# A change to a kernel

A Trainium2 kernel in raw Bass. Each change is traced through the code before it is run; then its result is given, and at the end why.

## The inputs

The reference program's inputs, by name, type and shape:

~~~text
x: float32 [4, 32, 128, 128]
L0_conv_norm1_w: float32 [1]
L0_conv_norm1_b: float32 [1]
L0_conv_Kcw: float32 [1, 32, 32, 17, 2]
L0_conv_Ksw: float32 [32, 1]
L0_conv_Qcw: float32 [1, 32, 32, 17, 2]
L0_conv_Qsw: float32 [32, 1]
L0_conv_Vcw: float32 [1, 32, 32, 17, 2]
L0_conv_Vsw: float32 [32, 1]
L0_conv_Pcw: float32 [32, 1, 64, 33, 2]
L0_conv_Psw: float32 [1, 32]
L0_conv_attn_w: float32 [1]
L0_conv_attn_b: float32 [1]
L0_conv_norm2_w: float32 [1]
L0_conv_norm2_b: float32 [1]
L0_conv_m0cw: float32 [1, 1, 64, 33, 2]
L0_conv_m0sw: float32 [1, 1]
L0_conv_m1cw: float32 [1, 1, 64, 33, 2]
L0_conv_m1sw: float32 [1, 1]
L0_conv_mon_w: float32 [1]
L0_conv_mon_b: float32 [1]
L1_attn_Wq: float32 [128, 128]
L1_attn_Wk: float32 [128, 128]
L1_attn_Wv: float32 [128, 128]
L1_ffn_gate_w: float32 [64, 128]
L1_ffn_gate_b: float32 [64]
L1_ffn_weight1: float32 [64, 129, 512]
L1_ffn_weight2: float32 [64, 513, 128]
~~~

## The kernel

This version passes the check below. Parts that the changes do not touch are left out, as marked.

~~~python
import numpy as np
import concourse.bass as bass
from concourse import mybir
from collections import defaultdict
from contextlib import ExitStack
F32 = mybir.dt.float32
F16 = mybir.dt.float16
BF16 = mybir.dt.bfloat16
ALU = mybir.AluOpType
ACT = mybir.ActivationFunctionType
AX = mybir.AxisListType
B, T, H, W = 4, 32, 128, 128
N = B * T
# ... lines 14 to 29 left out
NT = T
D = W
EX, HID, TOPK = 64, 512, 8
EG = 4
NEG = -1e30
SCALE = float(D) ** -0.5
# ... lines 36 to 41 stand in the diff
    return g * (g + 1)
def attention_plan():
    chunks, first, last = defaultdict(list), {}, {}
    s = left = UB * B
    for b in reversed(range(B)):
        for g in reversed(range(8)):
            due = UB * b + first_unit(g) - 3
# ... lines 49 to 56 left out
                    chunks[s].insert(0, (b, g, t, k))
                    left -= w
            first[b, g] = s
# ... lines 60 to 70 stand in the diff
                want.append((UB * b + first_unit(g + 2), UB * b + first_unit(g + 1) + 2, ("out", b, g, h), None))
    s = min(w[1] for w in want)
    while want:
        able = [w for w in want if w[1] <= s and (w[3] is None or w[3] in made)]
        if able:
            job = min(able)
            want.remove(job)
# ... lines 78 to 82 left out
CONST_LAYOUT = [("ident", 128), ("ones", 128), ("group", 128), ("mask", 128), ("fh", 66), ("fwr", 132), ("fwi", 132),
                ("ih", 128), ("iw", 128)]
def shape_constants():
# ... lines 86 to 89 left out
    c["ident"] = np.eye(128)
# ... lines 91 to 108 left out
        self.eng, self.sem, self.base, self.n = eng, sem, 0, 0
    def later(self, ins):
        self.n += 1
        ins.then_inc(self.sem, 1)
        self.eng.wait_ge(self.sem, self.base + self.n)
def conv_attn_hybrid(nc, io, out):
    with ExitStack() as ctx:
# ... lines 116 to 118 left out
        def sem(name):
            if name not in sems:
                sems[name] = ctx.enter_context(nc.semaphore(name))
            return sems[name]
        CW = sum(w for _, w in CONST_LAYOUT)
        U = sb("U", [128, N, W])
        V = sb("V", [128, 128 * 128])
        A = sb("A", [128, 2 * KX, N])
# ... lines 127 to 129 left out
        ST = sb("ST", [128, N, 6])
        MI = sb("MI", [128, 2128])
        PS = ctx.enter_context(nc.psum_tensor("PS", [128, 8, 512], F32))
# ... lines 133 to 138 left out
        ident, ones = cst["ident"], cst["ones"]
# ... lines 140 to 142 left out
        Af = A[:].rearrange("p k n -> p (k n)")
        Vn = V[:].rearrange("p (n w) -> p n w", w=W)
# ... lines 145 to 163 left out
        Pbt, Mt = (ST[:].rearrange("p n k -> p (n k)")[:, 128 * i:128 * i + 128] for i in range(2))
        rmx = mi(NH)
        lay = mi(8)
        WS = mi(8 * 128).rearrange("p (k n) -> p k n", k=8)
# ... lines 168 to 172 left out
        XET = Uf[:, 5376:9600].rearrange("p (k n) -> p k n", n=N)
# ... lines 174 to 179 left out
        YB = Uf[:, 0:8448].rearrange("p (c b k m) -> p c b k m", c=2, b=B, k=3)
        XR = Af.rearrange("p (c b k m) -> p c b k m", c=2, b=B, k=3)
# ... lines 182 to 184 left out
        WN = MI[:, 4 * KX:6 * KX].rearrange("p (l x) -> p l x", l=2)
        wrow = MI[0:1, 624:880].rearrange("p (l k c) -> p l k c", l=2, c=2)
        AM = Af.rearrange("p (c x n) -> p c x n", c=2, n=N)
        dc_part, image_var, image_rstd, image_diag = WS[:, 2, :], WS[:, 3, :], WS[:, 6, :], WS[:, 7, :]
        MV = WS[:, 0:2, :].rearrange("p k n -> p (k n)")
        root_args = [rc[:, 0:4], istat[:, 2:3], WS[:, 3, :], WS[:, 5, :], image_var, image_var, WS[:, 3, :]]
        XS = Af[:, 0:M]
        WP = V[0:NH, 0:2 * M].rearrange("p (k x c) -> p k x c", k=KY, c=2)
        QKV = V[0:NH, 4224:7488].rearrange("p (w k x c) -> p w k x c", w=3, k=LK, c=2)
        P3 = V[0:NH, 7488:13824].rearrange("p (k m) -> p k m", k=3)
        CR = V[0:NH, 13824:14368]
        CI = V[0:NH, 14368:14912]
        T1 = V[0:NH, 14912:15456]
        T2 = V[0:NH, 15456:16000]
# ... lines 199 to 206 stand in the diff
        ident16, mask16 = (WS[:, 4, 64 * i:64 * i + 64].bitcast(BF16) for i in range(2))
        identh = WS[:, 5, 0:64].bitcast(F16)
        AF = [Af, Z[:].rearrange("p c m -> p (c m)")]
# ... lines 210 to 217 left out
        tka, tkb = AF[1][:, 5360:5488], AF[1][:, 5488:5616]
# ... lines 219 to 223 left out
        WN3 = AF[1][:, 4480:4864].rearrange("p (c h) -> p c h", c=3)
        bmax = AF[1][:, 4864:4880]
        gmx = AF[1][:, 4884:4892].rearrange("p (q k) -> p q k", q=2)
        tkr = AF[1][:, 4896:5024]
        tkn = AF[1][:, 5024:5152]
        gwT = AF[1][:, 5152:5216]
        gwn = AF[1][0:EX, 5216:5344]
        gbs = AF[1][:, 5344:5345]
        top8 = AF[1][:, 5352:5360]
        stf = ST[:].rearrange("p n k -> p (n k)")
        poolT = stf[:, 0:EX * B + 28]
        b2n = AF[1][:, 5616:5744]
        outE = AF[1][:, 5744:6256].rearrange("p (q b o) -> p q b o", q=2, b=2)
        NF2, NTR, NIM = 11, 17, 32
        BY_DVE = {g for g in range(NTR) if g % 8 == 7}
        def rows_by(layer, k):
            by = lambda l, i: "i1_dve" if i % 5 in ((1, 3) if l == 1 else (2,)) else "i1_sc"
            mine = by(layer, k)
            return mine, sum(by(l, i) == mine for l in range(1, layer + 1) for i in range(NIM if l < layer else k + 1))
        NU = UB * B
        jobs, chunks = attention_plan()
        slots = range(min(jobs), max(jobs) + 4)
        row = [jobs[s] for s in slots if s in jobs]
        turn = {j: n for n, j in enumerate(row)}
        chunk_no = {c: n for n, c in enumerate(c for s in slots for c in chunks[s])}
        kind_no = {j: sum(i[0] == j[0] for i in row[:n]) for n, j in enumerate(row)}
        group_no = {(b, g): 8 * b + g for b in range(B) for g in range(8)}
        units = [(b, g, j) for b in range(B) for g in range(8) for j in range(2 * g + 2)]
        def key_tiles(u):
            b, g, j = units[u]
            at, out = 0, []
            for k in (2 * j, 2 * j + 1):
                q = 128 * max(0, k - 4 * g)
                out.append((k, q, at, 512 - q))
                at += 512 - q
            return out
# ... lines 260 to 268 stand in the diff
        MN = AF[1][:, 0:TOK].rearrange("p (t e) -> p t e", e=2 * EX)
        VG = V[:].rearrange("p (c k x) -> p c k x", c=4, k=2)
        W1B = VG[:, :, 0, :].rearrange("p c (e h) -> p c e h", e=EG)
        W2B = VG[:, :, 1, :].rearrange("p c (e k o) -> p c e k o", e=EG, k=4)
        B1T = MI[:, 0:EX * 4].rearrange("p (e k) -> p e k", k=4)
        HB = WS[:, 2, :].rearrange("p (c x) -> p c x", c=2)
        HG = [WS[:, 3, 0:96], WS[:, 6, 0:96]]
        OT = WS[:, 4:6, :].rearrange("p k n -> p (k n)").rearrange("p (b e) -> p b e", b=B)
        HP = [DB[:, 0, :], DB[:, 1, :]]
        RB = [DB[:, 2, 0:D], DB[:, 2, D:2 * D]]
        NG = EX // EG
        def sync_l1(sp):
# ... lines 281 to 283 left out
            for g in range(NG):
# ... lines 285 to 288 left out
                e = slice(EG * g, EG * g + EG)
# ... lines 290 to 292 left out
            for s in range(8):
                sp.wait_ge(sem("fin_ready"), 4 * s + 4)
                for b in range(2 * (s // 4), 2 * (s // 4) + 2):
                    i = T * b + 8 * (s % 4)
                    sp.dma_start(out_nat[:, i:i + 8, :], U[:, i:i + 8, :]).then_inc(sem("out_done"), 16)
# ... lines 298 to 307 stand in the diff
                if n:
                    before = row[n - 1]
                    done = {"kt": "kt_ev", "qp": "ql_ev", "m": "ml_ev", "out": "os_ev"}[before[0]]
                    pe.wait_ge(sem(done), kind_no[before] + 1)
            def turn_tokens(job):
                _, b, a, i = job
                pe.wait_ge(sem("tl_ready"), 8 * b + 2 * a + 2)
                for t in range(8):
                    mm = pe.transpose(PS[:, 7, :].bitcast(F16)[:, 128 * t:128 * t + 128], XHL[b % 2][i][:, 8 * a + t, :], identh)
                mm.then_inc(sem("kt_mm"), 1)
            def project(job):
                _, b, n, _ = job
                t = slice(512 * n, 512 * n + 512)
                pe.wait_ge(sem("kt_ev"), 8 * b + 2 * (n // 2) + 2)
                pe.matmul(PS[:, 7, :], AHL[0], KHL[b % 2][0][:, t], start=True, stop=False)
                pe.matmul(PS[:, 7, :], AHL[0], KHL[b % 2][1][:, t], start=False, stop=False)
                pe.matmul(PS[:, 7, :], AHL[1], KHL[b % 2][0][:, t], start=False, stop=True).then_inc(sem("qp_mm"), 1)
            def turn_maxima(job):
                _, b, g, _ = job
                pe.wait_ge(sem("mr_ready"), group_no[b, g] + 1)
                for t in range(4):
                    mm = pe.matmul(PS[0:1, 7, 128 * t:128 * t + 128], mr[:, g % 2, t:t + 1], ident, start=True, stop=True)
# ... lines 330 to 338 left out
                pe.wait_ge(sem("ql_ev"), 8 * b + g + 1)
# ... lines 340 to 350 left out
            def scores(u, i):
# ... lines 352 to 359 left out
                ks, qs = slice(128 * k, 128 * k + 128), slice(512 * g + q, 512 * g + 512)
# ... lines 361 to 449 left out
            def turn_hidden(g):
# ... lines 451 to 453 left out
                for k in range(4):
                    mm = pe.transpose(PS[:, 2 + g % 2, 128 * k:128 * k + 128], HP[g % 2][:, k:HID:4], ident)
# ... lines 456 to 465 left out
            def turn_result(g):
# ... lines 467 to 469 left out
                pe.transpose(PS[:, 6 + g % 2, 0:128], RB[g % 2], ident).then_inc(sem("rt_mm"), 1)
# ... lines 471 to 480 left out
            for q in range(2):
                mm = pe.transpose(PS[:, 4, 128 * q:128 * q + 128], OT[:, 2 * q:2 * q + 2, :].rearrange("p b e -> p (b e)"), ident)
            mm.then_inc(sem("oe_mm"), 1)
            pe.wait_ge(sem("oe_ready"), 1)
            for g in range(8 * B):
                q, t = g // 16, 2 * (g % 16)
                if g >= 4:
                    pe.wait_ge(sem("fin_ready"), g - 3)
                for j in range(2):
# ... lines 490 to 501 stand in the diff
                    ins = pool.tensor_scalar(x[:, t, :], U[:, n, :], tka[:, n:n + 1], tkb[:, n:n + 1], ALU.mult, ALU.add)
                pool_steps.later(ins)
                pool_steps.later(pool.memset(x[:, :, 0:1], 32.0 * KUP))
                pool.tensor_copy(XHL[b % 2][0][:, 4 * c:4 * c + 4, :], x).then_inc(sem("xh_pool"), 1)
            def add_out(job):
# ... lines 507 to 513 left out
                pool_steps.later(ins)
                u = U[:, NT * b + 4 * g + 2 * h:NT * b + 4 * g + 2 * h + 2, :]
                pool.tensor_tensor(u, u, x, ALU.add).then_inc(sem("or_ready"), 1)
            for s in slots:
                for b in range(B):
                    for c in range(8):
                        if prep_slot(b, c) == s and (b or c % 2):
# ... lines 521 to 533 stand in the diff
            def exponentials(u):
                w = width(u)
                s = PSf[:, 1024 * (u % 2):1024 * (u % 2) + w]
# ... lines 537 to 539 left out
                act.activation(EX32[u % 2][:, 0:w], s, ACT.Exp, scale=SCALE / (QUP * KUP), bias=pb).then_inc(sem("ex_ev"), 1)
                if u >= 3:
                    act.wait_ge(sem("pv_mm"), u - 2)
                act.activation(EHI[u % 3][:, 0:w], s, ACT.Exp, scale=SCALE / (QUP * KUP), bias=pb).then_inc(sem("hi_ev"), 1)
# ... lines 544 to 550 left out
            for s in slots:
# ... lines 552 to 555 left out
                if s in jobs:
                    kind, b, x, y = job = jobs[s]
                    if kind == "kt":
                        act.wait_ge(sem("kt_mm"), kind_no[job] + 1)
                        act.activation(KHL[b % 2][y][:, 1024 * x:1024 * x + 1024], PS[:, 7, :].bitcast(F16), ACT.Copy).then_inc(sem("kt_ev"), 1)
                    elif kind == "qp":
                        act.wait_ge(sem("qp_mm"), kind_no[job] + 1)
                        act.activation(QHL[b % 2][0][:, 512 * x:512 * x + 512], PS[:, 7, :], ACT.Copy, scale=QUP / (AUP * KUP)).then_inc(sem("qh_ev"), 1)
                    elif kind == "m":
                        act.wait_ge(sem("m_mm"), kind_no[job] + 1)
                        act.activation(QHL[b % 2][0][0:1, 512 * x:512 * x + 512], PS[0:1, 7, :], ACT.Copy, scale=-1.0 / (32.0 * KUP)).then_inc(sem("mh_ev"), 1)
# ... lines 567 to 569 left out
                        if n >= 2:
                            act.wait_ge(sem("or_ready"), n - 1)
                        act.activation(OTM[n % 2], PS[:, 7, :].rearrange("p (j d) -> p j d", j=2)[:, :, 0:130], ACT.Copy).then_inc(sem("os_ev"), 1)
# ... lines 573 to 579 stand in the diff
                for j in range(i, i + 4):
                    ins = act.activation(U[:, j, :], U[:, j, :], ACT.Identity, scale=tkr[:, j:j + 1], bias=tkn[:, j:j + 1])
                ins.then_inc(sem("xn_ready1"), 1)
            def gate_exp(q):
                act.wait_ge(sem("gm_ready"), q + 1)
                act.activation(LG[q], LG[q], ACT.Exp, bias=gmx[:, q, 0:1], accum_out=gmx[:, q, 1:2]).then_inc(sem("gexp_ready"), 1)
# ... lines 586 to 614 left out
        def fold_weights(dve, later):
            dve.wait_ge(sem("l1w_in"), 16 * 8)
            later(dve.tensor_copy(w0, WN3[:, :, 0]))
            for i in range(3):
# ... lines 619 to 624 stand in the diff
            dve.tensor_copy(WV[:, 0:128], PS[:, 1, 128:256])
            dve.memset(WV[:, 129:130], 0.0)
            dve.tensor_scalar(WV[:, 128:129], ident[:, 0:1], 1.0 / 32.0, None, ALU.mult)
            dve.tensor_copy(gwT, PS[:, 1, 384:384 + EX])
            dve.tensor_copy(identh, ident)
            dve.tensor_copy(ident16, ident)
# ... lines 631 to 648 stand in the diff
            dve.wait_ge(sem("norm_ready"), 1)
            def normalize(b, c):
                x = stage(b, c).rearrange("p (t d) -> p t d", d=D)
                for t in range(4):
                    n = NT * b + 4 * c + t
                    ins = dve.tensor_scalar(x[:, t, :], U[:, n, :], tka[:, n:n + 1], tkb[:, n:n + 1], ALU.mult, ALU.add)
                later(ins)
                dve.memset(x[:, :, 0:1], 32.0 * KUP).then_inc(sem("xn_dve"), 1)
            def split_low(b, c):
# ... lines 658 to 664 left out
                dve.tensor_tensor(lo, x, hi, ALU.subtract).then_inc(sem("tl_ready"), 1)
# ... lines 666 to 684 left out
            def finish_job(job):
                kind, b, x, y = job
                t = slice(512 * x, 512 * x + 512)
                if kind == "qp":
                    dve.wait_ge(sem("qh_ev"), kind_no[job] + 1)
                    dve.scalar_tensor_tensor(QHL[b % 2][1][:, t], PS[:, 7, :], QUP / (AUP * KUP), QHL[b % 2][0][:, t], ALU.mult, ALU.subtract).then_inc(sem("ql_ev"), 1)
                elif kind == "m":
                    dve.wait_ge(sem("mh_ev"), kind_no[job] + 1)
                    dve.scalar_tensor_tensor(QHL[b % 2][1][0:1, t], PS[0:1, 7, :], -1.0 / (32.0 * KUP), QHL[b % 2][0][0:1, t], ALU.mult, ALU.subtract).then_inc(sem("ml_ev"), 1)
                elif kind == "out":
                    n = kind_no[job]
                    dve.wait_ge(sem("os_ev"), n + 1)
                    dve.reciprocal(rd[:, n % 2, :], OTM[n % 2][:, :, 128]).then_inc(sem("rd_ready"), 1)
            def out_stats(job):
                _, b, g, h = job
                dve.wait_ge(sem("or_ready"), kind_no[job] + 1)
                for n in range(NT * b + 4 * g + 2 * h, NT * b + 4 * g + 2 * h + 2):
                    ins = dve.bn_stats(ST[:, n, :], U[:, n, :])
                return ins
            normalize(0, 0)
            for s in slots:
# ... lines 706 to 713 left out
                for b in range(B):
                    for c in range(8):
                        if prep_slot(b, c) + (1 if b else 0) == s:
                            if b == 0 and c in (2, 4, 6):
                                normalize(0, c)
# ... lines 719 to 727 stand in the diff
                for j in range(i, i + 4):
                    ins = dve.tensor_scalar(U[:, j, :], U[:, j, :], tkr[:, j:j + 1], tkn[:, j:j + 1], ALU.mult, ALU.add)
# ... lines 730 to 739 left out
            def pooled(q):
                return dve.tensor_copy(poolT[:, 0:EX * B].rearrange("p (e b) -> p e b", b=B)[:, :, 2 * q:2 * q + 2],
# ... lines 742 to 755 left out
            dve.memset(poolT[:, EX * B:], 0.0)
            for q in range(2):
                dve.wait_ge(sem("gexp_ready"), q + 1)
                later(dve.reciprocal(gmx[:, q, 2:3], gmx[:, q, 1:2]))
# ... lines 760 to 773 left out
            def take_hidden(g):
# ... lines 775 to 777 left out
                dve.tensor_tensor(HB[:, g % 2, :].rearrange("p (e k b) -> p e k b", e=EG, k=4),
                                  PS[:, 2 + g % 2, :].rearrange("p (k e r b) -> p r e k b", k=4, e=EG, b=B)[:, 0],
                                  B1T[:, EG * g:EG * g + EG, :].unsqueeze(3).broadcast_to([128, EG, 4, B]), ALU.add).then_inc(sem("h_ev"), 1)
# ... lines 781 to 785 left out
            def place_result(g):
                dve.wait_ge(sem("rt_mm"), g + 1)
                dve.tensor_copy(OT[:, :, EG * g:EG * g + EG], PS[:, 6 + g % 2, 0:128].rearrange("p (e r b) -> p r b e", e=EG, b=B)[:, 0]).then_inc(sem("ot_ev"), 1)
# ... lines 789 to 835 left out
        def forward_evacs(eng, layer, mmsem, scale):
# ... lines 837 to 853 left out
        def _(sp):
# ... lines 855 to 857 left out
            sp.dma_start(V[0:NH, 0:2 * M], io["L0_conv_Pcw"].rearrange("n o k x c -> n (o k x c)")).then_inc(sem("w_in"), 16)
# ... lines 859 to 880 left out
            for i in range(4):
                sp.dma_start(V[:, 4096 * i:4096 * (i + 1)], x_img[:, 4096 * i:4096 * (i + 1)]).then_inc(sem("xi_in"), 16)
# ... lines 883 to 914 left out
            for i, n in enumerate("qkv"):
                sp.dma_start(WN3[:, i, :], io[f"L1_attn_W{n}"]).then_inc(sem("l1w_in"), 16)
            sp.dma_start(gwn, io["L1_ffn_gate_w"]).then_inc(sem("l1w_in"), 16)
            for h in range(2):
                sp.dma_start(b2n[EX * h:EX * h + EX], io["L1_ffn_weight2"][:, HID, :]).then_inc(sem("l1w_in"), 16)
            for b2 in range(2):
                sp.dma_start(gbs[EX * b2:EX * b2 + EX], io["L1_ffn_gate_b"].unsqueeze(1)).then_inc(sem("l1w_in"), 16)
# ... lines 922 to 928 left out
        def _(pool):
            pool_steps = Steps(pool, sem("pool_step"))
            pool.wait_ge(sem("src_ready"), NIM // 2)
            pool.wait_ge(sem("src_odd"), NIM // 2)
            for i in range(N):
                ins = pool.tensor_scalar(U[:, i, :], U[:, i, :], WS[:, 4, i:i + 1], WS[:, 5, i:i + 1], ALU.mult, ALU.add)
            ins.then_inc(sem("a_kept"), 1)
            pool.wait_ge(sem("a_kept"), 1)
            for k in range(16):
                pool.wait_ge(sem(f"xr_in{k % 3}"), 16 * (k // 3 + 1))
                u = U[:, 8 * k:8 * k + 8, :]
# ... lines 940 to 952 stand in the diff
            pe.wait_ge(sem("consts_in"), 16)
            def half_forward(layer, k, src, bank_evac):
# ... lines 955 to 970 left out
            def weighted_modes(layer):
# ... lines 972 to 977 left out
                for g in range(NTR):
                    if g >= 4:
                        pe.wait_ge(sem("am_ev"), NTR * (layer - 1) + g - 3)
                    for x in range(2 * g, min(2 * g + 2, KX)):
                        for c in range(2):
                            mm = pe.matmul(PS[:, g % 4, 256 * (x % 2) + 128 * c:256 * (x % 2) + 128 * c + 128], Zk[:, c:c + 2, :, x], ident,
# ... lines 984 to 992 left out
            def plain_modes(layer):
                pe.wait_ge(sem("z_ready"), layer + 1)
                for g in range(NTR):
                    if g >= 4:
                        emptied(pe, "tr_ev", g - 4, layer, NTR)
                    for i in range(4 * g, min(4 * g + 4, 2 * KX)):
                        c, kx = divmod(i, KX)
                        mm = pe.matmul(PS[:, g % 4, 128 * (i % 4):128 * (i % 4) + 128], Zk[:, c:c + 2, :, kx], ident,
# ... lines 1001 to 1003 left out
            def inverse(layer):
# ... lines 1005 to 1028 left out
                    mm.then_inc(sem("i2_mm"), 1)
                rows(0)
                for k in range(NIM):
# ... lines 1032 to 1037 stand in the diff
                for q in range(2):
                    half_forward(0, 2 * c + q, lambda j: XN[:, c % 3, 4 * q + j, :], "f1_ev")
                pe.wait_ge(sem("xsq"), c + 1)
# ... lines 1041 to 1044 left out
            for c, src in enumerate((CR, CI)):
                for k in range(NLC):
                    w = min(128, ML - 128 * k)
                    mm = pe.transpose(PS[0:w, 5, 160 * c + 32 * k:160 * c + 32 * k + 32], src[:, 128 * k:128 * k + w], ident[0:NH, 0:NH])
# ... lines 1049 to 1054 left out
            pe.transpose(PS[:, 7, 0:128], SG[:, 6, :], ident)
            pe.transpose(PS[:, 7, 128:256], SG[:, 7, :], ident).then_inc(sem("once_mm"), 1)
            forward(0, "f2_mm_x")
            pe.wait_ge(sem("once_dve"), MADE["xe"])
            for g in range(9):
                if g >= 3:
                    pe.wait_ge(sem("xet_ev"), g - 2)
                for k in range(4 * g, min(4 * g + 4, 33)):
                    mm = pe.transpose(PS[:, g % 3, 128 * (k % 4):128 * (k % 4) + 128], Uf[:, 128 * k:128 * k + 128], ident)
# ... lines 1064 to 1066 left out
            for c in range(2):
                for k in range(NLC):
                    w = min(128, ML - 128 * k)
                    mm = pe.transpose(PS[0:w, (3, 4, 7)[(5 * c + k) // 4], 128 * ((5 * c + k) % 4):128 * ((5 * c + k) % 4) + 128],
                                      XL[:, c, 128 * k:128 * k + w], ident)
# ... lines 1072 to 1092 left out
            pe.transpose(PS[:, 6, 0:128], SG2, ident).then_inc(sem("once_mm"), 1)
# ... lines 1094 to 1129 left out
            for layer in (1, 2):
                for k in range(32):
                    if layer == 1 and k % 2:
                        pe.wait_ge(sem("src_odd"), k // 2 + 1)
                    else:
                        pe.wait_ge(sem("src_ready"), k // 2 + 1 if layer == 1 else NIM // 2 + k + 1)
# ... lines 1136 to 1142 left out
        def _(act):
            st = Steps(act, sem("act_step"))
            def root():
                root.n += 1
                act.wait_ge(sem("var_ready"), root.n)
                v = root_args[root.n - 1]
                act.activation(v, v, ACT.Sqrt).then_inc(sem("root_ready"), 1)
# ... lines 1150 to 1163 left out
            act.activation(XE, Z[:, 0:2, :], ACT.Copy, scale=float(np.sqrt(2.0))).then_inc(sem("xe_scaled"), 1)
# ... lines 1165 to 1195 left out
            def inverse_evacs(layer):
                for g in range(1, NTR, 2) if layer == 0 else ():
                    act.wait_ge(sem("tr_mm"), layer * NTR + g + 1)
                    act.activation(Af[:, 512 * g:512 * (g + 1)], PS[:, g % 4, :], ACT.Copy).then_inc(sem("tr_ev1"), 1)
# ... lines 1200 to 1203 left out
                for k in range(NIM):
# ... lines 1205 to 1208 left out
                    if layer:
                        if rows_by(layer, k)[0] == "i1_sc":
                            for j in range(4):
                                ins = act.activation(DB[0:66, k % 3, 128 * j:128 * j + 128], PS[0:66, 4 + k % 2, 128 * j:128 * j + 128],
                                                     ACT.Copy, scale=image_rstd[0:66, 4 * k + j:4 * k + j + 1])
# ... lines 1214 to 1219 left out
                if layer == 1:
                    gelu(NIM - 1)
            def gelu(k):
                act.wait_ge(sem("y1_ready"), k + 1)
                v = Vn[:, 4 * k:4 * k + 4, :]
# ... lines 1225 to 1229 left out
            for k in range(1, NIM, 2):
                for i in range(4 * k, 4 * k + 4):
                    ins = act.activation(Vn[:, i, :], U[:, i, :], ACT.Identity, scale=WS[:, 6, i:i + 1], bias=WS[:, 7, i:i + 1])
                ins.then_inc(sem("src_odd"), 1)
            for layer in (1, 2):
                act.wait_ge(sem("a_ready"), layer + 1)
                forward_evacs(act, layer, "f2_mm_m", 1.0)
# ... lines 1237 to 1247 stand in the diff
            st = Steps(dve, sem("dve_step"))
            later = st.later
            dve.wait_ge(sem("w_in"), 16 * (4 + 8 + 10))
            neg, pos = slice(33, 64), slice(31, 0, -1)
# ... lines 1252 to 1263 left out
            WPf = V[0:NH, 0:2 * M].rearrange("p (m c) -> p m c", c=2)
# ... lines 1265 to 1280 left out
            flat = V[0:NH, 4224:7488].rearrange("p (w m c) -> p w m c", w=3, c=2)
# ... lines 1282 to 1306 left out
            dve.tensor_reduce(G8[:, 4:8], m2.rearrange("p (b t) -> p b t", b=B), AX.X, ALU.add).then_inc(sem("once_dve"), 1)
# ... lines 1308 to 1312 left out
            dve.tensor_scalar(rv, rv, EPS, None, ALU.add).then_inc(sem("var_ready"), 1)
            dve.wait_ge(sem("root_ready"), 1)
# ... lines 1315 to 1340 left out
            dve.tensor_scalar(istat[:, 2:3], istat[:, 2:3], EPS, None, ALU.add).then_inc(sem("var_ready"), 1)
            dve.wait_ge(sem("root_ready"), 2)
# ... lines 1343 to 1401 left out
            for b in range(B):
                s = slice(32 * b, 32 * b + 32)
# ... lines 1404 to 1408 left out
            dve.scalar_tensor_tensor(Mt, Pbt, alpha, ident, ALU.mult, ALU.add).then_inc(sem("once_dve"), 1)
            dve.wait_ge(sem("once_mm"), ONCE["mix1"])
            dve.tensor_copy(istat[:, 0:1], PS[:, 7, 0:1]).then_inc(sem("once_dve"), 1)
            def value_sums(r):
                m = slice(MR * r, MR * r + MR)
# ... lines 1414 to 1431 left out
            Um = U[:].rearrange("p n w -> p w n")
# ... lines 1433 to 1436 left out
            def transposed_evacs(layer):
                for g in range(0, NTR, 2):
                    dve.wait_ge(sem("tr_mm"), layer * NTR + g + 1)
                    w = 512 if g < NTR - 1 else 256
                    dve.tensor_copy(Af[:, 512 * g:512 * g + w], PS[:, g % 4, 0:w]).then_inc(sem("tr_ev0"), 1)
            def image_stats(src, k):
# ... lines 1443 to 1451 stand in the diff
                later(dve.tensor_scalar(e, e, 1.0 / 128, None, ALU.mult))
                for i in (1, 4):
                    later(dve.scalar_tensor_tensor(t, s[:, i], 0.5, s[:, i], ALU.mult, ALU.mult))
                    later(dve.tensor_tensor(e, e, t, ALU.add))
# ... lines 1456 to 1460 left out
            for k in range(NIM):
                dve.wait_ge(sem("i2_mm"), k + 1)
                u = U[:, 4 * k:4 * k + 4, :]
                dve.tensor_tensor(u, u, PS[:, 6 + k % 2, :].rearrange("p (n w) -> p n w", w=W), ALU.add).then_inc(sem("i2_ev"), 1)
                if k >= 1:
                    dve.wait_ge(sem("i2_ev"), k)
                    image_stats(U, k - 1)
            dve.wait_ge(sem("i2_ev"), NIM)
            later(image_stats(U, NIM - 1))
            row_moments()
            dve.memset(lay[:, 0:1], 0.0).then_inc(sem("mv_ready"), 1)
            dve.wait_ge(sem("mv_mm"), 1)
            mu, e2, r, v = WS[:, 2, :], WS[:, 1, :], WS[:, 4, :], WS[:, 3, :]
# ... lines 1474 to 1476 left out
            dve.tensor_scalar(v, e2, EPS, None, ALU.add).then_inc(sem("var_ready"), 1)
            dve.wait_ge(sem("root_ready"), 3)
            later(dve.reciprocal(r, v))
            later(dve.tensor_scalar(r, r, PAR["attn_w"], None, ALU.mult))
            later(dve.tensor_tensor(v, r, r, ALU.mult))
            v2, r2, b2 = WS[:, 5, :], WS[:, 6, :], WS[:, 7, :]
            later(dve.tensor_tensor(v2, v, e2, ALU.mult))
            dve.tensor_scalar(v2, v2, EPS, None, ALU.add).then_inc(sem("var_ready"), 1)
            dve.wait_ge(sem("root_ready"), 4)
            later(dve.reciprocal(r2, v2))
# ... lines 1487 to 1501 left out
            for layer in (1, 2):
# ... lines 1503 to 1510 left out
                for x in range(KX):
# ... lines 1512 to 1515 left out
                    else:
                        dve.wait_ge(sem("am_act"), (NTR - len(BY_DVE)) * (layer - 1) + sum(g not in BY_DVE for g in range(x // 2 + 1)))
                    first = dve.scalar_tensor_tensor(AM[:, 0, x, :], t[:, 1], WN[:, layer - 1, x:x + 1], AM[:, 0, x, :], ALU.mult, ALU.add)
                    if x == 0:
                        later(first)
# ... lines 1521 to 1525 left out
                dve.tensor_tensor(image_diag, PS[:, 4, 0:128], ident, ALU.mult).then_inc(sem("dg_ready"), 1)
                dve.wait_ge(sem("once_mm"), ONCE[f"var{layer}"])
                dve.tensor_scalar(image_var, PS[:, 6, 0:128], 2.0 * 128, EPS, ALU.mult, ALU.add).then_inc(sem("var_ready"), 1)
                dve.wait_ge(sem("root_ready"), 4 + layer)
                dve.reciprocal(image_rstd, image_var).then_inc(sem("rs_ready"), 1)
                dve.wait_ge(sem("rs_ready"), layer)
                sw = PAR["m0sw"] if layer == 1 else PAR["m1sw"]
                for k in range(NIM + 1):
                    if k < NIM and rows_by(layer, k)[0] == "i1_dve":
                        dve.wait_ge(sem("i1_mm"), NIM * layer + k + 1)
                        if k >= 3:
                            dve.wait_ge(sem("i2_mm"), NIM * layer + k - 2)
# ... lines 1538 to 1543 left out
                    dve.wait_ge(sem("i2_mm"), NIM * layer + k)
                    v4 = Vn[:, 4 * k - 4:4 * k, :]
                    y = dve.scalar_tensor_tensor(v4, v4, sw, PS[:, 6 + (k - 1) % 2, :].rearrange("p (n w) -> p n w", w=W), ALU.mult, ALU.add)
                    y.then_inc(sem("i2_ev"), 1)
                    if layer == 1:
                        dve.wait_ge(sem("i2_ev"), NIM * layer + k)
                        dve.memset(lay[:, 7:8], 0.0).then_inc(sem("y1_ready"), 1)
# ... lines 1551 to 1556 stand in the diff
            dve.memset(lay[:, 0:1], 0.0).then_inc(sem("mv_ready"), 1)
            dve.wait_ge(sem("mv_mm"), 2)
            later(dve.tensor_copy(mu, PS[:, 0, 0:128]))
            later(dve.tensor_tensor(v, mu, mu, ALU.mult))
            later(dve.tensor_tensor(e2, PS[:, 0, 128:256], v, ALU.subtract))
            dve.tensor_scalar(v, e2, EPS, None, ALU.add).then_inc(sem("var_ready"), 1)
            dve.wait_ge(sem("root_ready"), 7)
            later(dve.reciprocal(v, v))
            later(dve.tensor_scalar(v, v, PAR["mon_w"], None, ALU.mult))
# ... lines 1566 to 1581 stand in the diff
        'L0_conv_Vsw', 'L0_conv_Pcw', 'L0_conv_Psw', 'L0_conv_attn_w', 'L0_conv_attn_b', 'L0_conv_norm2_w', 'L0_conv_norm2_b',
        'L0_conv_m0cw', 'L0_conv_m0sw', 'L0_conv_m1cw', 'L0_conv_m1sw', 'L0_conv_mon_w', 'L0_conv_mon_b', 'L1_attn_Wq',
        'L1_attn_Wk', 'L1_attn_Wv', 'L1_ffn_gate_w', 'L1_ffn_gate_b', 'L1_ffn_weight1', 'L1_ffn_weight2']
def kernel(**inputs):
# ... lines 1586 to 1597 left out
    out = nc.dram_tensor("out_0", (B, T, H, W), F32, kind="ExternalOutput").ap()
# ... lines 1599 to 1601 left out
~~~

## The check

Each version is built for the chip and then run in the instruction-level simulator with its race detector on. The run must end, and the outputs must be finite and agree with the reference within bounds. A version can fail by a data race, a semaphore race, a deadlock, NaN or inf, wrong values, a read of memory that it has not written, or a refusal by the build. The simulator fills memory that was never written with NaN and refuses most reads of bytes that still belong to an earlier tile.

## Change 1, to the kernel above

~~~diff
--- before.py
+++ after.py
@@ -36,6 +36,9 @@
 QUP, KUP = 16.0, 1024.0
 UB = 72
 CHUNK_COLUMNS = 1152
+LAST_IMAGES = 48
+STATS_AT = {1: 3, 2: 60, 3: 132}
+NORM_AT = {1: 20, 2: 70, 3: 142}
 LIFT = 8.0
 AUP = 64.0
 def first_unit(g):
@@ -60,11 +63,11 @@
     want, jobs, made = [], {}, {}
     for b in range(B):
         for a in range(4):
-            ready = UB * (b - 1) + 14 + 6 * a if b else first[0, 0] - 7 + 3 * a
+            ready = UB * (b - 1) + 14 + 6 * a if b > 1 else (first[0, 0] - 7 + 3 * a, 34 + 6 * a)[b]
             for i in range(2):
                 want.append((first[b, 2 * a] - 2, ready, ("kt", b, a, i), None))
             for n in (2 * a, 2 * a + 1):
-                want.append((first[b, n] - 1, ready, ("qp", b, n, 0), ("kt", b, a, 1)))
+                want.append((first[b, n] - 1, max(ready, LAST_IMAGES + 4) if b == 1 else ready, ("qp", b, n, 0), ("kt", b, a, 1)))
         for g in range(8):
             want.append((UB * b + first_unit(g) - 2, last[b, g] + 1, ("m", b, g, 0), ("qp", b, g, 0)))
             for h in range(2):
@@ -199,8 +202,8 @@
         x_nat = io["x"].rearrange("b t h w -> h (b t) w")
         x_img = io["x"].rearrange("b t h w -> (b t) (h w)")
         out_nat = out.rearrange("b t h w -> h (b t) w")
-        sets = [(V, 0), (V, 2048), (V, 4096), (V, 6144), (V, 8192), (V, 10240),
-                (V, 12288), (V, 14336), (Af, 0), (Af, 2048), (Af, 4096), (Af, 6144)]
+        sets = [(Af, 0), (Af, 2048), (V, 0), (V, 2048), (Af, 4096), (Af, 6144),
+                (V, 8192), (V, 10240), (V, 12288), (V, 14336), (V, 4096), (V, 6144)]
         KHL, QHL, XHL = ([[sets[6 * p + 2 * c + i][0][:, sets[6 * p + 2 * c + i][1]:sets[6 * p + 2 * c + i][1] + 2048].bitcast(F16)
                            for i in range(2)] for p in range(2)] for c in range(3))
         XHL = [[x.rearrange("p (t d) -> p t d", d=D) for x in pair] for pair in XHL]
@@ -260,9 +263,17 @@
         def width(u):
             return sum(w for _, _, _, w in key_tiles(u))
         def prep_slot(b, c):
-            return UB * (b - 1) + 3 + 3 * c if b else slots.start + 3 * (c // 2)
+            return UB * (b - 1) + (3, 22)[b == 1] + 3 * c if b else slots.start + 3 * (c // 2)
+        def image_slot(g):
+            return 2 * (g - 7)
+        def by_pool(g):
+            return g >= 8 and g % 2 == 1
+        def by_dve(g):
+            return g in (2, 5)
         def stage(b, c):
-            return Af[:, 512 * c:512 * c + 512] if b == 0 else AF[1][:, 3584:4096]
+            if b == 0 and c < 4:
+                return V[:, 512 * c:512 * c + 512]
+            return AF[1][:, 5744:6256] if b == 0 and c % 2 else AF[1][:, 3584:4096]
         XTS = [DB[:, 0, :], DB[:, 1, :], DB[:, 2, :], stf[:, 0:512]]
         LG = [Af[:, 0:TOK], Af[:, TOK:2 * TOK]]
         LR = [AF[1][:, 0:TOK], V[:, 3 * TOK:4 * TOK]]
@@ -298,10 +309,6 @@
             sp.wait_ge(sem("out_done"), 16 * 4 * B)
         def tensor_l1(pe):
             pe.wait_ge(sem("l1w_in"), 16 * 8)
-            pe.wait_ge(sem("fold_ready"), 1)
-            pe.matmul(PS[:, 1, 0:128], WN3[:, 0, :], WN3[:, 1, :], start=True, stop=True)
-            pe.transpose(PS[:, 1, 128:256], WN3[:, 2, :], ident)
-            pe.transpose(PS[:, 1, 384:384 + EX], gwn, ident[0:EX, 0:EX]).then_inc(sem("wt_mm"), 1)
             pe.wait_ge(sem("wt_ready"), 1)
             def spare_bank(job):
                 n = turn[job]
@@ -490,12 +497,29 @@
                     mm = pe.matmul(PS[:, g % 4, 256 * j:256 * j + 256], LG[q][:, 128 * (t + j):128 * (t + j) + 128],
                                    outE[:, q].rearrange("p b o -> p (b o)"), start=True, stop=True)
                 mm.then_inc(sem("fin_mm"), 1)
+        def add_images(pool, g):
+            if by_dve(g):
+                pool.wait_ge(sem("mn_dve"), sum(by_dve(i) for i in range(g + 1)))
+            elif not by_pool(g):
+                pool.wait_ge(sem("mn_act"), sum(not by_dve(i) and not by_pool(i) for i in range(g + 1)))
+            u = U[:, 4 * g:4 * g + 4, :]
+            pool.tensor_tensor(u, u, Vn[:, 4 * g:4 * g + 4, :], ALU.add).then_inc(sem("x1_ready"), 1)
         def pool_l1(pool, pool_steps):
-            pool.wait_ge(sem("norm_ready"), 1)
+            def last_norm(g):
+                if by_pool(g):
+                    for i in range(4 * g, 4 * g + 4):
+                        ins = pool.tensor_scalar(Vn[:, i, :], Vn[:, i, :], WS[:, 3, i:i + 1], WS[:, 7, i:i + 1], ALU.mult, ALU.add)
+                    pool_steps.later(ins)
+                add_images(pool, g)
             def normalize(b, c):
+                if c == 0 or b == 0 and c == 1:
+                    pool.wait_ge(sem("norm_ready"), b + 1)
                 x = stage(b, c).rearrange("p (t d) -> p t d", d=D)
                 if b:
                     pool.wait_ge(sem("tl_ready"), 8 * b + c)
+                elif c == 7:
+                    pool.wait_ge(sem("tl_ready"), 6)
+                if b >= 2:
                     pool.wait_ge(sem("pv_mm"), UB * (b - 1))
                 for t in range(4):
                     n = NT * b + 4 * c + t
@@ -521,13 +545,19 @@
                             normalize(b, c)
                 if s in jobs and jobs[s][0] == "out":
                     add_out(jobs[s])
+                for g in range(8, NIM):
+                    if image_slot(g) == s:
+                        last_norm(g)
+        def last_norm(act, g):
+            for i in range(4 * g, 4 * g + 4):
+                ins = act.activation(Vn[:, i, :], Vn[:, i, :], ACT.Identity, scale=WS[:, 3, i:i + 1], bias=WS[:, 7, i:i + 1])
+            ins.then_inc(sem("mn_act"), 1)
         def scalar_l1(act):
-            def root8():
-                act.wait_ge(sem("var_ready"), 8 + root8.n)
-                act.activation(WS[:, 1, :], WS[:, 3, :], ACT.Sqrt).then_inc(sem("root_ready"), 1)
-                root8.n += 1
-            root8.n = 0
-            root8()
+            def root_tokens(b):
+                act.wait_ge(sem("var_ready"), 8 + b)
+                n = slice(NT * b, NT * b + NT) if b < B else slice(0, N)
+                act.activation(WS[:, 1, n], WS[:, 6, n], ACT.Sqrt).then_inc(sem("root_ready"), 1)
+            root_tokens(0)
             def cast_high(c):
                 act.wait_ge(sem("xn_dve"), c // 2 + 1)
                 act.activation(XHL[0][0][:, 4 * c:4 * c + 4, :], stage(0, c).rearrange("p (t d) -> p t d", d=D), ACT.Copy).then_inc(sem("xh_act"), 1)
@@ -573,7 +603,13 @@
                 for c in range(2, 8, 2):
                     if prep_slot(0, c) == s:
                         cast_high(c)
-            root8()
+                for g in range(8, NIM):
+                    if image_slot(g) == s and not by_pool(g):
+                        last_norm(act, g)
+                for b in range(1, B):
+                    if NORM_AT[b] == s:
+                        root_tokens(b)
+            root_tokens(B)
             act.wait_ge(sem("coef_ready"), 1)
             def norm_chunk(c):
                 i = NT * (2 * (c // 8) + 1) + 4 * (c % 8)
@@ -619,6 +655,7 @@
                 ins = dve.tensor_scalar(WN3[:, i, :], WN3[:, i, :], w0[:, i:i + 1], None, ALU.subtract)
             ins.then_inc(sem("fold_ready"), 1)
             dve.memset(pb, LIFT * float(np.log(2.0)))
+        def take_weights(dve, later):
             dve.wait_ge(sem("wt_mm"), 1)
             later(dve.tensor_scalar(AHL[0], PS[:, 1, 0:128], AUP, None, ALU.mult))
             dve.scalar_tensor_tensor(AHL[1], PS[:, 1, 0:128], AUP, AHL[0], ALU.mult, ALU.subtract)
@@ -631,18 +668,24 @@
             dve.tensor_copy(mask16, cst["mask"]).then_inc(sem("wt_ready"), 1)
         def vector_l1(dve, st, image_stats, row_moments):
             later = st.later
-            def token_norm(ready):
-                row_moments()
-                m, e, v = WS[:, 0, :], WS[:, 1, :], WS[:, 3, :]
+            def token_variance(n):
+                row_moments(n)
+                m, e, v = WS[:, 0, n], WS[:, 1, n], WS[:, 6, n]
                 later(dve.tensor_tensor(v, m, m, ALU.mult))
                 later(dve.tensor_tensor(v, e, v, ALU.subtract))
                 dve.tensor_scalar(v, v, EPS, None, ALU.add).then_inc(sem("var_ready"), 1)
+            def token_norm(n, ready):
+                m, e = WS[:, 0, n], WS[:, 1, n]
                 dve.wait_ge(sem("root_ready"), ready)
-                later(dve.reciprocal(tkr, e))
-                later(dve.scalar_tensor_tensor(tkn, m, -1.0, tkr, ALU.mult, ALU.mult))
-            token_norm(8)
-            later(dve.tensor_scalar(tka, tkr, KUP, None, ALU.mult))
-            dve.tensor_scalar(tkb, tkn, KUP, None, ALU.mult).then_inc(sem("norm_ready"), 1)
+                later(dve.reciprocal(tkr[:, n], e))
+                later(dve.scalar_tensor_tensor(tkn[:, n], m, -1.0, tkr[:, n], ALU.mult, ALU.mult))
+            def batch_norm(b):
+                n = slice(NT * b, NT * b + NT)
+                token_norm(n, 8 + b)
+                later(dve.tensor_scalar(tka[:, n], tkr[:, n], KUP, None, ALU.mult))
+                dve.tensor_scalar(tkb[:, n], tkn[:, n], KUP, None, ALU.mult).then_inc(sem("norm_ready"), 1)
+            token_variance(slice(0, NT))
+            batch_norm(0)
             tick = lay[:, 0:1]
             later(dve.memset(tick, 0.0))
             dve.memset(tick, 0.0).then_inc(sem("l1_start"), 1)
@@ -719,9 +762,20 @@
                             split_low(b, c)
                 if s - 3 in jobs and jobs[s - 3][0] == "out":
                     ins = out_stats(jobs[s - 3])
+                for b in range(1, B):
+                    if 0 <= s - STATS_AT[b] < 16 and (s - STATS_AT[b]) % (2 if b == 1 else 1) == 0 and (b == 1 or s - STATS_AT[b] < 8):
+                        g = 8 * b + (s - STATS_AT[b]) // (2 if b == 1 else 1)
+                        dve.wait_ge(sem("x1_ready"), g + 1)
+                        image_stats(U, g).then_inc(sem("st_ready"), 1)
+                    if NORM_AT[b] == s:
+                        dve.wait_ge(sem("st_ready"), 8 * b)
+                        token_variance(slice(NT * b, NT * b + NT))
+                    if NORM_AT[b] + 1 == s:
+                        batch_norm(b)
             ins.then_inc(sem("stats_done"), 1)
             dve.wait_ge(sem("stats_done"), 1)
-            token_norm(9)
+            token_variance(slice(0, N))
+            token_norm(slice(0, N), 8 + B)
             dve.memset(lay[:, 2:3], 0.0).then_inc(sem("coef_ready"), 1)
             def norm_chunk(c):
                 i = NT * 2 * (c // 8) + 4 * (c % 8)
@@ -940,13 +994,8 @@
                 pool.tensor_tensor(u, u, AF[1][:, 1024 * (k % 3):1024 * (k % 3 + 1)].rearrange("p (i w) -> p i w", w=W),
                                    ALU.add).then_inc(sem("ax_ready"), 1)
             pool.wait_ge(sem("ax_ready"), 16)
-            for g in range(NIM):
-                if g % 4 == 3:
-                    pool.wait_ge(sem("mn_dve"), g // 4 + 1)
-                else:
-                    pool.wait_ge(sem("mn_act"), 3 * (g // 4) + g % 4 + 1)
-                u = U[:, 4 * g:4 * g + 4, :]
-                pool.tensor_tensor(u, u, Vn[:, 4 * g:4 * g + 4, :], ALU.add).then_inc(sem("x1_ready"), 1)
+            for g in range(8):
+                add_images(pool, g)
             pool_l1(pool, pool_steps)
         @block.tensor
         def _(pe):
@@ -1032,6 +1081,13 @@
                     if k + 1 < NIM:
                         rows(k + 1)
                     columns(k)
+                    if layer == 2 and k == 12:
+                        token_weights()
+            def token_weights():
+                pe.wait_ge(sem("fold_ready"), 1)
+                pe.matmul(PS[:, 1, 0:128], WN3[:, 0, :], WN3[:, 1, :], start=True, stop=True)
+                pe.transpose(PS[:, 1, 128:256], WN3[:, 2, :], ident)
+                pe.transpose(PS[:, 1, 384:384 + EX], gwn, ident[0:EX, 0:EX]).then_inc(sem("wt_mm"), 1)
             A_modes = Af.rearrange("p (c n) -> p c n", n=N)
             for c in range(16):
                 pe.wait_ge(sem(f"xn_in{c % 3}"), 16 * (c // 3 + 1))
@@ -1237,11 +1293,9 @@
                 inverse_evacs(layer)
             root()
             act.wait_ge(sem("fin_coef"), 1)
-            for g in range(NIM):
-                if g % 4 < 3:
-                    for i in range(4 * g, 4 * g + 4):
-                        ins = act.activation(Vn[:, i, :], Vn[:, i, :], ACT.Identity, scale=WS[:, 3, i:i + 1], bias=WS[:, 7, i:i + 1])
-                    ins.then_inc(sem("mn_act"), 1)
+            for g in range(8):
+                if not by_dve(g):
+                    last_norm(act, g)
             scalar_l1(act)
         @block.vector
         def _(dve):
@@ -1443,9 +1497,9 @@
                 for j in range(4):
                     ins = dve.bn_stats(ST[:, 4 * k + j, :], src[:, 4 * k + j, :])
                 return ins
-            def row_moments():
-                s = ST[:].rearrange("p n k -> p k n")
-                t, m, e = WS[:, 2, :], WS[:, 0, :], WS[:, 1, :]
+            def row_moments(n=slice(0, N)):
+                s = ST[:, n, :].rearrange("p n k -> p k n")
+                t, m, e = WS[:, 2, n], WS[:, 0, n], WS[:, 1, n]
                 later(dve.tensor_tensor(m, s[:, 1], s[:, 4], ALU.add))
                 later(dve.tensor_scalar(m, m, 0.5, None, ALU.mult))
                 later(dve.tensor_tensor(e, s[:, 2], s[:, 5], ALU.add))
@@ -1551,6 +1605,11 @@
                     elif k >= 2:
                         dve.wait_ge(sem("i2_ev"), NIM * layer + k - 1)
                         image_stats(Vn, k - 2)
+                    if layer == 2 and k == 6:
+                        dve.wait_ge(sem("a_kept"), 1)
+                        fold_weights(dve, later)
+                    if layer == 2 and k == 18:
+                        take_weights(dve, later)
             dve.wait_ge(sem("i2_ev"), 3 * NIM)
             later(image_stats(Vn, NIM - 1))
             row_moments()
@@ -1566,16 +1625,14 @@
             later(dve.tensor_tensor(b2, mu, v, ALU.mult))
             dve.tensor_scalar(b2, b2, -1.0, PAR["mon_b"], ALU.mult, ALU.add).then_inc(sem("fin_coef"), 1)
             dve.wait_ge(sem("fin_coef"), 1)
-            dve.wait_ge(sem("a_kept"), 1)
-            fold_weights(dve, later)
-            for g in range(NIM + 5):
-                if g < NIM and g % 4 == 3:
+            for g in range(8):
+                if by_dve(g):
                     for i in range(4 * g, 4 * g + 4):
                         ins = dve.tensor_scalar(Vn[:, i, :], Vn[:, i, :], WS[:, 3, i:i + 1], WS[:, 7, i:i + 1], ALU.mult, ALU.add)
                     ins.then_inc(sem("mn_dve"), 1)
-                if g >= 5:
-                    dve.wait_ge(sem("x1_ready"), g - 4)
-                    ins = image_stats(U, g - 5)
+            for g in range(8):
+                dve.wait_ge(sem("x1_ready"), g + 1)
+                ins = image_stats(U, g)
             later(ins)
             vector_l1(dve, st, image_stats, row_moments)
 _INS = ['x', 'L0_conv_norm1_w', 'L0_conv_norm1_b', 'L0_conv_Kcw', 'L0_conv_Ksw', 'L0_conv_Qcw', 'L0_conv_Qsw', 'L0_conv_Vcw',
~~~

### Trace

1. The diff, in order.
- New constants `LAST_IMAGES`, `STATS_AT`, `NORM_AT`.
- `attention_plan`: batch 1's `kt` jobs become ready at 34 + 6a, its `qp` jobs at 52 or later.
- `sets`: the homes of KHL, QHL and XHL move between Af and V.
- `prep_slot`, `image_slot`, `by_pool`, `by_dve`, `stage`: batch 1 preparation at 22 + 3c; image g at slot 2(g-7); new stages.
- tensor_l1: the weight matmuls on bank 1 move into `inverse`, layer 2, after k = 12.
- Pool: `add_images`, images 8..31 inside the slot loop, `norm_ready` per batch.
- ACT: `last_norm` and `root_tokens` in the slot loop.
- DVE: fold/take weights during layer 2; statistics and norms per batch; WS[:,6] for variance.
- Prologues cut to 8 images; `row_moments(n)`.

2. Early weights. Does the move cycle? DVE folds after k = 6 and increments `fold_ready`; PE waits for it after k = 12; DVE takes `wt_mm` at k = 18, which needs only `i2_mm` through 17. PE gets past k = 12 with DVE's evacuations through k = 12 only. No cycle appears. The load side (`l1w_in`) is queued by lines left out. Bank 1 is clear of banks 4 to 7 that the inverse passes use. `identh` and `ident16` sit in WS[:,4:6], which pool reads until `a_kept`; the new wait on `a_kept` at k = 6 covers that.

3. Semaphore counts. `var_ready` and `root_ready` stand at 7 after the last root. `root_tokens(b)` waits for 8 + b, and DVE waits for `root_ready` 8 + b, with B giving 12. `mn_dve` counts images 2 and 5; `mn_act` counts 0,1,3,4,6,7 and then even images: image 8 waits for 7, image 30 for 18. `st_ready` reaches 8 for b = 1. All agree.

4. Batch 0 stages. `stage(0, c<4)` is V 0..2048 (images 0..3), written after `norm_ready` 1, which follows `x1_ready` 8. QHL[0] is V 0..4096; `qp(0,n)` follows `kt(0,a,1)`, hence `tl_ready` 2a + 2, so the stage underneath has been split. c = 7 shares 5744..6256 with c = 5 and waits for `tl_ready` 6. Closed.

5. Slot order for batch 1. Image 8 is added at pool slot 2, image 15 at 16; DVE statistics run at slots 3..17, variance at 20, `batch_norm(1)` at 21, pool's `normalize(1,0)` at 22. XHL[1] covers V 4096..8192, images 8..15, and `norm_ready` 2 follows `x1_ready` 16. Ordered.

6. KHL[1] is V 8192..12288, images 16..23. `kt(1,0,1)` at about slot 35 writes V 10240..10752, image 20, which pool reads at slot 26. Its PE wait, `tl_ready` 10, only covers pool slot 25. Is there another chain? Normalization c = 2 at pool slot 28 raises `xh_pool`, which the split of the low part at DVE slot 29 evidently consumes (its wait is left out). DVE's later low parts feed PE, and ACT's `act.wait_ge(sem("pv_mm"), u - 2)` brings that back by slot 34. Likely ordered, though part of that chain is in unseen lines.

7. QHL[1] is V 12288..16384, images 24..31. The high half (V 12288..14336, images 24..27) is read by pool at slots 34..40, before `normalize(1,7)` at 43. The low half is V 14336 + 256n for `qp(1,n)`, written by DVE: `dve.scalar_tensor_tensor(QHL[b % 2][1][:, t], PS[:, 7, :], ...)`. n = 0,1 lie on image 28 (slot 42), n = 2,3 on image 29 (slot 44), n = 4,5 on image 30 (slot 46), n = 6,7 on image 31 (slot 48).

8. When do those writes come? From slot 52 the plan takes the lowest deadline. Deadlines are `first[1,n] - 1`, roughly 60, 62, 65, 70, 77, 86 from the due slots 69, 71, 75, 81, 89, 99 and 1152 columns a slot. `m(0,7)` takes about slot 54, so `qp(1,4)` falls near slot 57. The two `out(0,6)` jobs are ready at 58.

9. What orders pool's read of image 30 before DVE's write of V 15360..15616? Pool's read is `pool.tensor_tensor(u, u, Vn[:, 4 * g:4 * g + 4, :], ALU.add).then_inc(sem("x1_ready"), 1)` with g = 30, giving `x1_ready` 31. DVE waits on `x1_ready` in the slot loop only at g + 1: 9..16, then 17..24 from slot 60, then 25..32 from slot 132. The value 31 is not awaited by slot 57.

10. Other pool signals. `xh_pool` for batch 1 ends with `normalize(1,7)` at slot 43; batch 2 starts at 75. `or_ready`: `out(0,5,0)` and `out(0,5,1)` are ready at 44 with deadline 56, below the waiting `kt(1,…)` deadlines, so slots 44 and 45; DVE awaits the second (12) at slot 48. That covers image 29 at slot 44, since `add_out` of slot 45 follows it. Image 30 comes at pool slot 46, after it. The next `or_ready` increment belongs to slot 58, awaited by DVE at slot 61.

11. Indirect routes. `qh_ev` comes from ACT, and ACT's only printed waits on pool are `act.wait_ge(sem("or_ready"), n - 1)`; at slot 45 it asks for 10, at 58 for 11. PE's printed waits near the job, `kt_ev` and the `ql_ev` in `spare_bank`, carry nothing of pool's past slot 45. So between slots 46 and 57 nothing printed carries pool's progress to DVE. The four-slot margin of `LAST_IMAGES + 4` is program position on separate engines. The Trainium skill's architecture page says engines run in parallel and synchronize only through semaphores.

12. Could the plan be off enough to close it? It would take `out(0,5,1)` at slot 47 or later, or `qp(1,4)` finishing after slot 61. Neither follows from the printed deadlines, and `qp(1,5)` around slot 60 has the same exposure. The exact chunk packing is left out, so a slot or two of play remains.

13. Weighing: counts, bank use and the early weights hold. The exposed pair is pool's read of V image 30 against DVE's write of QHL[1][1] for `qp(1,4)`: no semaphore path joins them. It would probably run in the right order in time, so values would be right, but the race detector should report it. The forecast is a data race, with some doubt from the hidden lines.

Verdict before the run: it fails with a data race (chance of passing: 36 in 100).

### Result

The version failed with a data race.

~~~text
RaceCondition: Single-core race (core 0)
WRITE(V) without proper synchronization with prior op READ(V) which is Pool instruction #332, but this WRITE is only synchronized with Pool instructions through #331.
Prior Instruction I-977 :  PL TensorTensor wait:S[mn_act]>=18 out=[dt.float32@U_set+15360:[[16384, 128], [1, 512]]] in=[dt.float32@U_set+15360:[[16384, 128], [1, 512]], dt.float32@V_set+15360:[[16384, 128], [1, 512]]] op=AluOpType.add  update:S[x1_ready]++1
Current Instruction I-19204 : DVE TensorScalarPtr wait:S[qh_ev]>=13 out=[dt.float16@V_set+30720:[[32768, 128], [1, 512]]] in=[dt.float32@PS_set+3584:[[4096, 128], [1, 512]], 0.000244140625, dt.float16@V_set+26624:[[32768, 128], [1, 512]]] op0=AluOpType.mult reverse0=False op1=AluOpType.subtract reverse1=False apply_transpose=False is_tensor_scalar_addr=False is_scalar_tensor_tensor=True is_tensor_tensor_scan=False negate_second_output=False  update:S[ql_ev]++1
~~~

## Trying a fix

Step 9 found this fault. I-977 is Pool's #332, the add of image 30 at V 15360; I-19204 is `qp(1,4)` in `finish_job`, with `qh_ev` 13. DVE is synchronized only through #331. The repair waits there for `x1_ready` 32, covering image 31 under `qp(1,6)` and `qp(1,7)` too.

~~~diff
--- before.py
+++ after.py
@@ -730,4 +730,6 @@
                 t = slice(512 * x, 512 * x + 512)
                 if kind == "qp":
+                    if b == 1:
+                        dve.wait_ge(sem("x1_ready"), NIM)
                     dve.wait_ge(sem("qh_ev"), kind_no[job] + 1)
                     dve.scalar_tensor_tensor(QHL[b % 2][1][:, t], PS[:, 7, :], QUP / (AUP * KUP), QHL[b % 2][0][:, t], ALU.mult, ALU.subtract).then_inc(sem("ql_ev"), 1)
~~~

Pool raises `x1_ready` once per image, so 32 covers every read of V under `QHL[1]`. Image 31 falls at pool slot 48 and the first batch 1 `qp` job at 52 or later, so no cycle is expected. Later waits for 17 to 32 stay valid. ACT's high halves lie on images 24 to 27, likely ordered by earlier signals. The remaining risk is a second hazard later in the run, among the moved homes or behind left-out lines. Chance of passing: 80 in 100.

The patched version passed the check.

The run confirms that the one wait closes the reported race, with no deadlock; the patched version was not run on a chip. It cures the fault and keeps the change. Waiting for 32 already at `qp(1,0)` is more order than the low half's first four jobs need, since they lie on images 28 and 29. No race was reported at ACT's high halves; which path orders them rests partly on left-out lines.

## Why change 1 failed

A write over memory that another engine still reads needs a semaphore path from that read. The Trainium skill's architecture page calls unsynced concurrent access to the same memory a real hazard. Before the change Pool added all images before `pool_l1`, DVE awaited every `x1_ready` count before `norm_ready`, and `QHL[1]` lay in Af. `LAST_IMAGES + 4` sets only a place in the program. An early DVE write on a chip would corrupt image 30's sum in U (not run).

The trace in hindsight. Steps 7 to 11 decided it, naming both accesses exactly.

One side remark is false. Step 2 says "The load side (`l1w_in`) is queued by lines left out", but the `sp.dma_start` lines that raise it are printed: three for `WN3`, one for `gwn`, two each for `b2n` and `gbs`, eight in all, matching `16 * 8`. Part of what precedes them is left out.

Step 8's slot 57 and step 10's slots 44 and 45 rest on a plan partly left out; the result settles step 12's doubt. Step 6's ordering of the `KHL[1]` writes leaned on unseen lines; the message does not name them, and the patched version passed with no wait added there.

To carry over. When a buffer is moved onto memory that another engine still reads, or those reads are moved later, find a semaphore path, direct or through other engines, from the last such read to each first overwrite; a later slot number in the plan gives no order between engines.
